# A change to a kernel

A Trainium2 kernel in Tile. Each change is traced through the code before it is run; then its result is given, and at the end why.

## The inputs

The reference program's inputs, by name, type and shape:

~~~text
L0_attn_x: float32 [2, 1024, 256]
L0_attn_Wq: float32 [256, 256]
L0_attn_Wk: float32 [256, 256]
L0_attn_Wv: float32 [256, 256]
L0_attn_Wp: float32 [256, 256]
L0_attn_bp: float32 [256]
L0_ffn_W_fc: float32 [1024, 256]
L0_ffn_W_proj: float32 [256, 1024]
L1_attn_wq_a: float32 [192, 256]
L1_attn_q_a_ln_w: float32 [192]
L1_attn_wq_b: float32 [3072, 192]
L1_attn_wkv_a: float32 [128, 256]
L1_attn_kv_a_ln_w: float32 [64]
L1_attn_wkv_b: float32 [4096, 64]
L1_attn_wo: float32 [256, 2048]
L1_ffn_w1: float32 [704, 256]
L1_ffn_w2: float32 [704, 256]
L1_ffn_w3: float32 [256, 704]
~~~

## The kernel

This version passes the check below. Parts that the changes do not touch are left out, as marked.

~~~python
from contextlib import ExitStack
import concourse.bass as bass
import concourse.tile as tile
from concourse import mybir
from concourse._compat import with_exitstack
from concourse.masks import make_identity
F32 = mybir.dt.float32
BF16 = mybir.dt.bfloat16
AF = mybir.ActivationFunctionType
ALU = mybir.AluOpType
AX = mybir.AxisListType
P = 128
B, S, E = 2, 1024, 256
NT = B * S // P
TB = S // P
KC = E // P
SC = 512
H0, D0 = 16, 16
HID0 = 1024
NH, NOPE, ROPE, VH = 16, 128, 64, 128
LQ, LKV = 192, 64
# ... lines 22 to 24 left out
HC1 = 6
HID1P = HC1 * P
QK_SCALE = (NOPE + ROPE) ** -0.5
MASKED = -3.0e38
@with_exitstack
def two_layers(ctx: ExitStack, tc: tile.TileContext, a: dict, out: bass.AP):
    nc = tc.nc
    x_d = a["x"].rearrange("(n p) e -> p n e", p=P)
    out_d = out.rearrange("b (n p) e -> p (b n) e", p=P)
    const = ctx.enter_context(tc.tile_pool(name="const", bufs=1))
    small = ctx.enter_context(tc.tile_pool(name="small", bufs=8))
    main = ctx.enter_context(tc.tile_pool(name="main", bufs=1))
    x_sb = main.tile([P, NT, E], F32, tag="x", name="x_sb")
    for g in range(4):
# ... lines 39 to 52 stand in the diff
    for key, v in (("ln", 1e-5), ("rms0", 1.1920929e-07), ("rms1", 1e-6)):
        eps[key] = const.tile([P, 1], F32, tag=f"eps_{key}", name=f"eps_{key}")
        nc.gpsimd.memset(eps[key], v)
    turn = [0]
    def copy_out(dst, src, scale=None):
        turn[0] += 1
        if turn[0] % 2:
            if scale is None:
                nc.vector.tensor_copy(dst, src)
            else:
                nc.vector.tensor_scalar(dst, src, scale, None, ALU.mult)
        else:
            nc.scalar.activation(dst, src, AF.Copy, scale=1.0 if scale is None else scale)
    def layernorm_T(scratch, xnT, ps_bank):
        mv = scratch.tile([P, NT, 2], F32, tag="ln_mv", name="ln_mv")
        rstd = scratch.tile([P, NT], F32, tag="ln_rstd", name="ln_rstd")
        for g in range(4):
            for n in range(4 * g, 4 * g + 4):
                st = small.tile([P, 6], F32, tag="ln_st", name="ln_st")
                nc.vector.bn_stats(st, x_sb[:, n, :])
# ... lines 73 to 75 left out
            nc.vector.reciprocal(r, r)
            for n in range(4 * g, 4 * g + 4, 2):
                pt = ps_bank("t")
                for k in range(2):
                    xn = scratch.tile([P, E], F32, tag="xn", name="xn")
                    nc.vector.tensor_scalar(
                        xn, x_sb[:, n + k, :], mv[:, n + k, 0:1], rstd[:, n + k : n + k + 1],
                        ALU.subtract, ALU.mult,
                    )
                    for kc in range(KC):
                        nc.tensor.transpose(
                            pt[:, (2 * kc + k) * P : (2 * kc + k + 1) * P],
                            xn[:, kc * P : (kc + 1) * P], ident,
                        )
                copy_out(
                    xnT[:, :, n * P : (n + 2) * P], pt.rearrange("p (c t) -> p c t", c=KC)
                )
    with ExitStack() as scope:
        w0 = scope.enter_context(tc.tile_pool(name="w0", bufs=1))
# ... lines 95 to 109 stand in the diff
        wp = w0.tile([P, KC, E], F32, tag="wp", name="wp")
        nc.gpsimd.dma_start(wp, a["wp"])
        bp = w0.tile([P, E], F32, tag="bp", name="bp")
        nc.gpsimd.dma_start(bp, a["bp"])
        wfc = w0.tile([P, KC, HID0], F32, tag="wfc", name="wfc")
        nc.gpsimd.dma_start(wfc, a["wfc"])
        wpr = w0.tile([P, HID0 // P, E], F32, tag="wpr", name="wpr")
        nc.gpsimd.dma_start(wpr, a["wpr"])
        half1 = w0.tile([P, P], BF16, tag="half1", name="half1")
        nc.gpsimd.memset(half1, 0.0)
        nc.gpsimd.memset(half1[0:64, 0:64], 1.0)
        nc.gpsimd.memset(half1[64:128, 64:128], 1.0)
        stage = []
        for i in range(3):
            t = l0.tile([P, H0, GC], F32, tag=f"stage{i}", name=f"stage{i}")
            nc.gpsimd.memset(t, 0.0 if i == 0 else 1.0)
            stage.append(t)
        nmx = []
        for k in range(2):
            t = l0.tile([P, TB, P], F32, tag=f"nmx{k}", name=f"nmx{k}")
            nc.gpsimd.memset(t, 0.0)
            nmx.append(t)
        xnT = main.tile([P, KC, B * S], F32, tag="xnT", name="xnT0")
        layernorm_T(l0t, xnT, ps_bank)
        for n in range(NT):
# ... lines 135 to 167 stand in the diff
                for kc in range(KC):
                    nc.tensor.matmul(
# ... lines 170 to 181 stand in the diff
            got = []
            for i in (1, 0, 2):
                st = stage[i]
                src = rows[b, i].rearrange("(j d) t -> d j t", d=D0)
# ... lines 186 to 192 stand in the diff
                got.append(t)
            heads[g] = got
        def turn_values(g, half):
# ... lines 196 to 369 stand in the diff
                        start=(kc == 0), stop=(kc == KC - 1),
                    )
                r = l0t.tile([P, SC], F32, tag="relu", name="relu")
                nc.scalar.activation(r, ph, AF.Relu)
                nc.vector.tensor_tensor(hT[:, hc, :], r, r, ALU.mult)
                sq = l0t.tile([P, SC], F32, tag="sq", name="sq")
                nc.gpsimd.tensor_tensor(sq, hT[:, hc, :], hT[:, hc, :], ALU.mult)
                nc.tensor.matmul(
                    pm[0:1, :], ones[:, 0:1], sq, start=(hc == 0), stop=(hc == NH0 - 1)
# ... lines 379 to 385 stand in the diff
                    start=True, stop=True,
                )
            rn = l0t.tile([P, 4], F32, tag="rn", name="rn")
# ... lines 389 to 395 stand in the diff
                        start=(hc == 0), stop=(hc == NH0 - 1),
                    )
                xt = x_sb[:, 4 * n + t, :]
                nc.vector.scalar_tensor_tensor(
                    xt, po[:, :E], rn[:, t : t + 1], xt, ALU.mult, ALU.add
                )
    with ExitStack() as scope:
        l1 = scope.enter_context(tc.tile_pool(name="l1", bufs=1))
        phase = ExitStack()
        l1t = phase.enter_context(tc.tile_pool(name="l1t", bufs=2))
        big = phase.enter_context(tc.tile_pool(name="big", bufs=3))
        dram = scope.enter_context(tc.tile_pool(name="dram1", bufs=1, space=bass.MemoryType.DRAM))
        ps = phase.enter_context(tc.tile_pool(name="ps", bufs=2, space=bass.MemoryType.PSUM))
        def big_tile(shape, name):
            return big.tile(shape, F32, tag="big", name=name)
        def ps_wide():
            return ps.tile([P, 2 * SC], F32, tag="wide", name="ps_wide")
        def ps_bank(tag):
            return ps.tile([P, SC], F32, tag=tag, name=f"ps_{tag}")
        wa = l1t.tile([P, KC, LQ + LKV + ROPE], F32, tag="wa", name="wa", bufs=1)
        nc.sync.dma_start(wa, a["wa"])
        w1 = l1t.tile([P, KC, HID1P], F32, tag="w1", name="w1", bufs=1)
        nc.scalar.dma_start(w1, a["w1"])
        w2 = l1t.tile([P, KC, HID1P], F32, tag="w2", name="w2", bufs=1)
        nc.gpsimd.dma_start(w2, a["w2"])
        w3 = l1t.tile([P, HC1, E], F32, tag="w3", name="w3", bufs=1)
        nc.scalar.dma_start(w3, a["w3"])
        cosk = l1t.tile([P, TB, 32], F32, tag="cosk", name="cosk", bufs=1)
        nc.sync.dma_start(cosk, a["cosk"])
        sink = l1t.tile([P, TB, 32], F32, tag="sink", name="sink", bufs=1)
        nc.sync.dma_start(sink, a["sink"])
        lnq = l1t.tile([RC, 2], F32, tag="lnq", name="lnq", bufs=1)
        nc.sync.dma_start(lnq, a["lnq"])
        lnkv = l1t.tile([P, LKV], F32, tag="lnkv", name="lnkv", bufs=1)
# ... lines 430 to 441 stand in the diff
        ckv = l1t.tile([P, NT, LKV + ROPE], F32, tag="ckv", name="ckv", bufs=1)
        ssq = l1t.tile([P, NT], F32, tag="ssq", name="ssq", bufs=1)
        ssk = l1t.tile([P, NT], F32, tag="ssk", name="ssk", bufs=1)
        for n in range(NT):
            pa = ps_bank("o")
            for kc in range(KC):
                nc.tensor.matmul(
                    pa[:, : LQ + LKV + ROPE], xnT[:, kc, n * P : (n + 1) * P], wa[:, kc, :],
                    start=(kc == 0), stop=(kc == KC - 1),
                )
            nc.vector.tensor_copy(qa[:, n, :], pa[:, :LQ])
            nc.vector.tensor_copy(ckv[:, n, :], pa[:, LQ : LQ + LKV + ROPE])
            jq = l1t.tile([P, LQ], F32, tag="sg", name="jq")
            nc.scalar.activation(jq, pa[:, :LQ], AF.Square, accum_out=ssq[:, n : n + 1])
            jk = l1t.tile([P, LKV], F32, tag="sg", name="jk")
            nc.scalar.activation(jk, pa[:, LQ : LQ + LKV], AF.Square, accum_out=ssk[:, n : n + 1])
        for ss, width in ((ssq, LQ), (ssk, LKV)):
            nc.scalar.activation(ss, ss, AF.Sqrt, bias=eps["rms1"], scale=1.0 / width)
            nc.vector.reciprocal(ss, ss)
        nc.vector.tensor_scalar(ssq, ssq, QK_SCALE, None, ALU.mult)
        def ternary1(w, key):
            n = w.shape[1]
            tot = small.tile([P, 1], F32, tag="tot", name="tot")
            nc.vector.tensor_reduce(tot, w, AX.X, ALU.add, apply_absolute_value=True)
            pt = ps_bank("t")
            nc.tensor.matmul(pt[:, 0:1], ones, tot, start=True, stop=True)
            th = small.tile([P, 2], F32, tag="th", name="th")
            nc.vector.tensor_scalar(
                th[:, 0:1], pt[:, 0:1], 1.0 / (HID1 * E), 1e-8, ALU.mult, ALU.add
            )
            nc.vector.tensor_scalar(th[:, 1:2], th[:, 0:1], -0.5, None, ALU.mult)
            nc.vector.tensor_scalar(th[:, 0:1], th[:, 0:1], 0.5, None, ALU.mult)
            neg = big_tile([P, n], f"neg_{key}")
            nc.gpsimd.tensor_scalar(neg, w, th[:, 1:2], None, ALU.is_lt)
            nc.vector.scalar_tensor_tensor(w, w, th[:, 0:1], neg, ALU.is_gt, ALU.subtract)
# ... lines 477 to 479 left out
        x1 = dram.tile([B * S, E], F32, tag="x1", name="x1")
        x1_d = x1.rearrange("(n p) e -> p n e", p=P)
        for n in range(B * S // SC):
            hid = big_tile([P, HC1, SC], f"hid_{n}")
            for hc in range(HC1):
                pw = ps_wide()
                for i, w in enumerate((w1, w2)):
                    for kc in range(KC):
                        nc.tensor.matmul(
                            pw[:, i * SC : (i + 1) * SC], w[:, kc, hc * P : (hc + 1) * P],
                            xnT[:, kc, n * SC : (n + 1) * SC],
                            start=(kc == 0), stop=(kc == KC - 1),
                        )
                sg = l1t.tile([P, SC], F32, tag="sg", name="sg")
                nc.scalar.activation(sg, pw[:, :SC], AF.Sigmoid)
                nc.vector.tensor_tensor(hid[:, hc, :], sg, pw[:, SC:], ALU.mult)
            for t in range(4):
                po = ps_bank("o")
                for hc in range(HC1):
                    nc.tensor.matmul(
                        po[:, :E], hid[:, hc, t * P : (t + 1) * P], w3[:, hc, :],
                        start=(hc == 0), stop=(hc == HC1 - 1),
                    )
                xt = x_sb[:, 4 * n + t, :]
                nc.vector.tensor_tensor(xt, xt, po[:, :E], ALU.add)
            nc.sync.dma_start(x1_d[:, 4 * n : 4 * n + 4, :], x_sb[:, 4 * n : 4 * n + 4, :])
        qnT = main.tile([RC, 2, B * S], F32, tag="xnT", name="qnT")
        for n in range(NT):
            nc.gpsimd.tensor_scalar(qa[:, n, :], qa[:, n, :], ssq[:, n : n + 1], None, ALU.mult)
        for n in range(0, NT, 4):
            for c in range(2):
                pt = ps_bank("t")
                for k in range(4):
                    nc.tensor.transpose(
                        pt[:RC, k * P : (k + 1) * P], qa[:, n + k, c * RC : (c + 1) * RC], ident
                    )
                nc.vector.tensor_scalar(
                    qnT[:, c, n * P : (n + 4) * P], pt[:RC, :], lnq[:, c : c + 1], None, ALU.mult
                )
        kv = l1t.tile([P, NT, LKV], F32, tag="kv", name="kv", bufs=1)
        for n in range(NT):
            nc.vector.scalar_tensor_tensor(
                kv[:, n, :], ckv[:, n, 0:LKV], ssk[:, n : n + 1], lnkv, ALU.mult, ALU.mult
# ... lines 523 to 525 left out
        for b in range(B):
            n0, n1 = b * TB, (b + 1) * TB
            even, odd = pe[:, n0:n1, :, 0], pe[:, n0:n1, :, 1]
            r = [l1t.tile([P, TB, 32], F32, tag=f"rk{i}", name=f"rk{i}", bufs=1) for i in range(4)]
            nc.gpsimd.tensor_tensor(r[0], even, cosk, ALU.mult)
            nc.gpsimd.tensor_tensor(r[1], odd, sink, ALU.mult)
            nc.gpsimd.tensor_tensor(r[2], odd, cosk, ALU.mult)
            nc.gpsimd.tensor_tensor(r[3], even, sink, ALU.mult)
            nc.gpsimd.tensor_tensor(ckv[:, n0:n1, LKV : LKV + 32], r[0], r[1], ALU.subtract)
            nc.gpsimd.tensor_tensor(ckv[:, n0:n1, LKV + 32 :], r[2], r[3], ALU.add)
        kT = l1.tile([P, B * S], F32, tag="kT", name="kT")
        for n in range(0, NT, 4):
            pt = ps_bank("t")
# ... lines 539 to 550 left out
        for p in range(NPAIR):
            t = {}
            for key, shape in (
                ("wbn", [P, 2, LQ]), ("wka", [P, 2, LKV]), ("wva", [P, 2, LKV]), ("wo", [P, 2, E]),
            ):
                t[key] = l1t.tile(shape, F32, tag=key, name=key)
                nc.sync.dma_start(t[key], a[key][:, 2 * p : 2 * p + 2, :])
            pm = ps_bank("t")
            for c in range(2):
                for hh in range(2):
                    at = c * P + hh * LKV
                    nc.tensor.matmul(
                        pm[:RC, at : at + LKV], t["wbn"][:, hh, c * RC : (c + 1) * RC],
                        t["wka"][:, hh, :], start=True, stop=True,
                    )
            copy_out(wm[:, :, p, :], pm[:RC, : 2 * P].rearrange("p (c h) -> p c h", c=2))
            pv = ps_bank("t")
            for hh in range(2):
                nc.tensor.matmul(
                    pv[hh * LKV : (hh + 1) * LKV, :E], t["wva"][:, hh, :], t["wo"][:, hh, :],
                    start=True, stop=True,
                )
            copy_out(wvo[:, p, :], pv[:, :E])
        phase.close()
        att = scope.enter_context(tc.tile_pool(name="att1", bufs=2))
        ps = scope.enter_context(tc.tile_pool(name="ps1", bufs=2, space=bass.MemoryType.PSUM))
        NH2 = NH // 2
        QP = NPAIR // 2
        def bank(tag):
            return ps.tile([P, SC], F32, tag=tag, name=f"ps_{tag}")
        blocks = [(b, i) for b in range(B) for i in reversed(range(TB))]
        qc, xt_in = {}, {}
        def query_half(b, i, g):
            tok = slice((b * TB + i) * P, (b * TB + i + 1) * P)
            box = {}
            def begin():
                if g == 0:
                    qc[b, i] = att.tile([P, 2, 2, QP, P], F32, tag="qc", name="qc")
                    for key in ("cosq", "sinq"):
                        box[key] = att.tile([P, P], F32, tag=key, name=key)
                        nc.sync.dma_start(box[key], a[key][:, i * P : (i + 1) * P])
                    qc[b, i, "trig"] = box
                box.update(qc[b, i, "trig"])
            def project(key, w):
                def f(r):
                    if r == 0:
                        box[key] = bank("t")
                    for c in range(2):
                        nc.tensor.matmul(
                            box[key][:, r * P : (r + 1) * P], w[:, c, QP * g + r, :], qnT[:, c, tok],
                            start=(c == 0), stop=(c == 1),
                        )
                return [lambda r=r: f(r) for r in range(QP)]
            def rotate():
                pw = box["pe"]
                cos, sin = (box[k].unsqueeze(1).to_broadcast([P, QP, P]) for k in ("cosq", "sinq"))
                t1 = att.tile([P, QP, P], F32, tag="t1", name="t1", bufs=1)
                nc.vector.tensor_tensor(t1, cos, pw.rearrange("p (r t) -> p r t", t=P), ALU.mult)
                t2 = att.tile([P, QP, P], F32, tag="t2", name="t2", bufs=1)
                for lo, hi in ((0, 64), (64, 0)):
                    nc.scalar.copy(t2[lo : lo + 64].rearrange("p r t -> p (r t)"), pw[hi : hi + 64])
                nc.gpsimd.tensor_tensor(t2, t2, sin, ALU.mult)
                for hh in range(2):
                    for x in range(2):
                        at = 64 * x + 32 * hh
                        nc.gpsimd.tensor_tensor(
                            qc[b, i][64 + 32 * x : 96 + 32 * x, g, hh], t1[at : at + 32],
                            t2[at : at + 32], ALU.add,
                        )
            def latent():
                for hh in range(2):
                    nc.scalar.copy(
                        qc[b, i][0:64, g, hh].rearrange("p r t -> p (r t)"),
                        box["lat"][64 * hh : 64 * hh + 64],
                    )
            return begin, project("pe", wpe), rotate, project("lat", wm), latent
        class Step:
            pass
        def new_step(b, i, g):
            s = Step()
            s.b, s.i, s.g = b, i, g
            s.nsb = 4 * (i + 1)
            s.pT = att.tile([P, 4 * TB, NH2, 32], F32, tag="pT", name="pT")
            s.rsum = att.tile([P, NH2], F32, tag="rsum", name="rsum")
            return s
        def scores(s, h, n0):
            w = P * (s.i + 1)
            n1 = min(n0 + SC, w)
            if n0 == 0:
                s.p = att.tile([P, S], F32, tag="p", name="p", bufs=4)
                s.nmax = None
            sc = bank("s")
            nc.tensor.matmul(
                sc[:, : n1 - n0], qc[s.b, s.i][:, s.g, h // QP, h % QP, :],
# ... lines 645 to 651 stand in the diff
            )
            s.nmax = nmax
            if n1 == w:
                p, rsum = s.p, s.rsum[:, h : h + 1]
                nc.scalar.activation(
                    p[:, :w], p[:, :w], AF.Exp, bias=nmax, scale=-1.0, accum_out=rsum
                )
        def turn_over(s, h, p):
            nc.vector.transpose(s.pT[:, : s.nsb, h, :], p[:, : 32 * s.nsb])
        def inverse(s):
            rinv = att.tile([P, NH2], F32, tag="rinv", name="rinv")
            nc.vector.reciprocal(rinv, s.rsum)
            rb = att.tile([P, QP, 2, 64], F32, tag="rb", name="rb")
            nc.gpsimd.tensor_copy(
                rb, rinv.rearrange("p (h r) -> p r h", h=2).unsqueeze(3).to_broadcast([P, QP, 2, 64])
            )
            s.rb = rb
        def inverse_T(s):
            pr = bank("t")
            for r in range(QP):
                nc.tensor.transpose(
                    pr[:, r * P : (r + 1) * P], s.rb[:, r].rearrange("p h d -> p (h d)"), ident
                )
            s.rT = att.tile([P, SC], F32, tag="rT", name="rT")
            nc.scalar.copy(s.rT, pr)
        def product(s, sb):
            if sb == 0:
                s.o = ps.tile([P, 4, SC], F32, tag="o", name="ps_o", bufs=1)
            for hh in range(2):
                for c in range(4):
                    nc.tensor.matmul(
                        s.o[64 * hh : 64 * hh + 64, c, : QP * 32],
                        vrep[32 * c : 32 * c + 32, s.b * 32 + sb, :],
                        s.pT[32 * c : 32 * c + 32, sb, QP * hh : QP * hh + QP, :],
                        start=(sb == 0), stop=(sb == s.nsb - 1), tile_position=(32 * c, 64 * hh),
                    )
        def normalize(s):
            s.xT = att.tile([P, QP, P], F32, tag="xT", name="xT", bufs=3)
            nc.vector.tensor_tensor(
                s.xT.rearrange("p r (c y) -> p r c y", c=4),
                s.o[:, :, : QP * 32].rearrange("p c (r y) -> p r c y", r=QP),
                s.rT.rearrange("p (r c y) -> p r c y", r=QP, c=4), ALU.mult,
            )
        def output(s0, s1):
            n = s0.b * TB + s0.i
            box = {}
            def f(r):
                if r == 0:
                    box["o"] = bank("t")
                    box["x"] = att.tile([P, E], F32, tag="xin", name="xin")
                    nc.sync.dma_start(box["x"], x1_d[:, n, :])
                nc.tensor.matmul(
                    box["o"][:, :E], (s0, s1)[r // QP].xT[:, r % QP, :], wvo[:, r, :],
                    start=(r == 0), stop=(r == NPAIR - 1),
                )
            def done():
                nc.vector.tensor_tensor(box["x"], box["x"], box["o"][:, :E], ALU.add)
                nc.sync.dma_start(out_d[:, n, :], box["x"])
            return [lambda r=r: f(r) for r in range(NPAIR)], done
        with tc.manual_schedule():
            for g in range(2):
                begin, pe_, rot, lat, copy = query_half(*blocks[0], g)
# ... lines 714 to 719 left out
                copy()
            steps = [(b, i, g) for b, i in blocks for g in range(2)]
            lag = []
            prev, older = None, None
            for at in range(len(steps) + 2):
                s = new_step(*steps[at]) if at < len(steps) else None
                side = [[] for _ in range(NH2 + 1)]
                late = [[] for _ in range(NH2 + 1)]
                if s is not None and s.g == 0:
                    nxt = blocks[at // 2 + 1] if at // 2 + 1 < len(blocks) else None
                if prev is not None:
                    late[1].append(lambda: inverse(prev))
                if s is not None and nxt is not None:
                    begin, pe_, rot, lat, copy = query_half(*nxt, s.g)
                    side[0] += [begin] + pe_
                    late[1].append(rot)
                    side[2] += lat
                    late[3].append(copy)
                if older is not None and older.g == 1:
                    ops, done = output(oldest, older)
                    side[1] += ops
                    late[2].append(done)
                if prev is not None:
                    n = prev.nsb
                    for sb in range(n):
                        side[2 + 6 * sb // n].append(lambda sb=sb: product(prev, sb))
# ... lines 746 to 760 left out
def _layout(i):
# ... lines 762 to 766 left out
    for key in ("q", "k", "v"):
# ... lines 768 to 773 left out
    wb = i["L1_attn_wq_b"].reshape(NH, NOPE + ROPE, LQ)
# ... lines 775 to 784 left out
    for key in ("w1", "w2"):
# ... lines 786 to 813 left out
~~~

## The check

Each version is built for the chip and then run in the instruction-level simulator with its race detector on. The run must end, and the outputs must be finite and agree with the reference within bounds. A version can fail by a data race, a semaphore race, a deadlock, NaN or inf, wrong values, a read of memory that it has not written, or a refusal by the build. The simulator fills memory that was never written with NaN and refuses most reads of bytes that still belong to an earlier tile. Tile gives a tile its slot at its first write; tiles of one tag take their slots in the order in which the code first writes them, while other ready work may be reordered; a deadlock over slots is found when the kernel is built.

## Change 1, to the kernel above

~~~diff
--- before.py
+++ after.py
@@ -39,14 +39,14 @@
         nc.sync.dma_start(x_sb[:, 4 * g : 4 * g + 4, :], x_d[:, 4 * g : 4 * g + 4, :])
     ident = const.tile([P, P], F32, tag="ident", name="ident")
     make_identity(nc, ident)
-    ident_b = const.tile([P, P], BF16, tag="ident_b", name="ident_b")
-    make_identity(nc, ident_b)
-    mask_b = const.tile([P, P], BF16, tag="mask_b", name="mask_b")
-    nc.gpsimd.memset(mask_b, 0.0)
+    maskz = const.tile([P, SC], BF16, tag="maskz", name="maskz")
+    nc.gpsimd.memset(maskz, 0.0)
     nc.gpsimd.affine_select(
-        out=mask_b, in_=mask_b, compare_op=ALU.is_ge, fill=MASKED, base=0,
+        out=maskz[:, SC - P :], in_=maskz[:, SC - P :], compare_op=ALU.is_ge, fill=MASKED, base=0,
         pattern=[[-1, P]], channel_multiplier=1,
     )
+    zeros = const.tile([P, 1], BF16, tag="zeros", name="zeros")
+    nc.gpsimd.memset(zeros, 0.0)
     ones = const.tile([P, P], F32, tag="ones", name="ones")
     nc.gpsimd.memset(ones, 1.0)
     eps = {}
@@ -95,15 +95,15 @@
         ps0 = scope.enter_context(tc.tile_pool(name="ps0", bufs=1, space=bass.MemoryType.PSUM))
         phase = ExitStack()
         l0 = phase.enter_context(tc.tile_pool(name="l0", bufs=1))
-        l0t = phase.enter_context(tc.tile_pool(name="l0t", bufs=2))
-        att = phase.enter_context(tc.tile_pool(name="att0", bufs=3))
         dram = phase.enter_context(tc.tile_pool(name="dram0", bufs=1, space=bass.MemoryType.DRAM))
+        first = ExitStack()
+        l0t = first.enter_context(tc.tile_pool(name="l0a", bufs=2))
         NG = 4 * B
         GC = 4 * D0
         def ps_pair():
-            return ps0.tile([P, 2, SC], F32, tag="w", name="ps_w", bufs=3)
-        def ps_bank(tag):
-            return ps0.tile([P, SC], F32, tag=tag, name=f"ps_{tag}")
+            return ps0.tile([P, 2, SC], F32, tag="s", name="ps_s", bufs=2)
+        def ps_bank(_=None):
+            return ps0.tile([P, SC], F32, tag="m", name="ps_m", bufs=3)
         wqkv = l0.tile([P, 3, KC, E], F32, tag="wqkv", name="wqkv")
         for i, key in enumerate(("wq", "wk", "wv")):
             nc.scalar.dma_start(wqkv[:, i], a[key])
@@ -135,33 +135,27 @@
             nc.gpsimd.tensor_tensor(x_sb[:, n, :], x_sb[:, n, :], bp, ALU.add)
         def ternary(w):
             n = w.shape[1]
-            wb = l0t.tile([P, n], BF16, tag="q_wb", name="q_wb", bufs=1)
+            wb = l0t.tile([P, n], BF16, tag="q_wb", name="q_wb")
             nc.scalar.copy(wb, w)
-            ab = l0t.tile([P, n], BF16, tag="q_ab", name="q_ab", bufs=1)
+            ab = l0t.tile([P, n], BF16, tag="q_ab", name="q_ab")
             nc.scalar.activation(ab, wb, AF.Abs)
-            tot = ps_bank("t")
+            tot = ps_bank()
             nc.tensor.matmul(tot[:, :n], half1, ab, start=True, stop=True)
-            sc = l0t.tile([P, n], BF16, tag="q_sc", name="q_sc", bufs=1)
+            sc = l0t.tile([P, n], BF16, tag="q_sc", name="q_sc")
             nc.vector.tensor_scalar(sc, tot[:, :n], 1.0 / 64, 1e-8, ALU.mult, ALU.max)
-            th = l0t.tile([P, n], F32, tag="q_th", name="q_th", bufs=1)
+            th = l0t.tile([P, n], F32, tag="q_th", name="q_th")
             nc.gpsimd.tensor_scalar(th, sc, 0.5 + 1.0 / 512, None, ALU.mult)
-            pos = l0t.tile([P, n], F32, tag="q_pos", name="q_pos", bufs=1)
+            pos = l0t.tile([P, n], F32, tag="q_pos", name="q_pos")
             nc.vector.tensor_tensor(pos, wb, th, ALU.is_gt)
-            neg = l0t.tile([P, n], F32, tag="q_neg", name="q_neg", bufs=1)
+            neg = l0t.tile([P, n], F32, tag="q_neg", name="q_neg")
             nc.vector.scalar_tensor_tensor(neg, th, -1.0, wb, ALU.mult, ALU.is_gt)
             nc.gpsimd.tensor_tensor(pos, pos, neg, ALU.subtract)
             nc.gpsimd.tensor_tensor(pos, pos, sc, ALU.mult)
             nc.gpsimd.tensor_tensor(pos, pos, w, ALU.subtract)
             nc.gpsimd.tensor_tensor(w, w, pos, ALU.add)
-        quant = [lambda c=c, h=h: ternary(wfc[:, c, h * SC : (h + 1) * SC]) for c in range(KC) for h in range(2)]
-        quant += [
-            lambda c=c: ternary(wpr[:, 2 * c : 2 * c + 2, :].rearrange("p c e -> p (c e)"))
-            for c in range(4)
-        ]
-        proj, rows = {}, {}
+        rows = {}
         def project(b, i, m):
-            if m == 0:
-                proj[b, i] = l0.tile([P, 2, S], F32, tag=f"proj{i}", name=f"proj{i}_{b}")
+            proj = l0.tile([P, S], F32, tag="proj", name=f"proj{i}_{b}_{m}", bufs=3)
             pw = ps_pair()
             for n in range(2):
                 at = b * S + n * SC
@@ -170,12 +164,20 @@
                         pw[:, n, :], wqkv[:, i, kc, m * P : (m + 1) * P],
                         xnT[:, kc, at : at + SC], start=(kc == 0), stop=(kc == KC - 1),
                     )
-            copy_out(
-                proj[b, i][:, m, :], pw.rearrange("p n s -> p (n s)"), 0.25 if i == 0 else None
-            )
+            copy_out(proj, pw.rearrange("p n s -> p (n s)"), 0.25 if i == 0 else None)
             if m == 0:
                 rows[b, i] = dram.tile([2 * P, S], F32, tag=f"rows{b}{i}", name=f"rows{b}{i}")
-            nc.sync.dma_start(rows[b, i][m * P : (m + 1) * P, :], proj[b, i][:, m, :])
+            nc.sync.dma_start(rows[b, i][m * P : (m + 1) * P, :], proj)
+        for i in (1, 0, 2):
+            for m in range(2):
+                project(0, i, m)
+        for c in range(KC):
+            for h in range(2):
+                ternary(wfc[:, c, h * SC : (h + 1) * SC])
+        for c in range(4):
+            ternary(wpr[:, 2 * c : 2 * c + 2, :].rearrange("p c e -> p (c e)"))
+        first.close()
+        l0t = phase.enter_context(tc.tile_pool(name="l0t", bufs=2))
         heads, values = {}, {}
         def gather(g):
             b, h4 = divmod(g, 4)
@@ -186,7 +188,7 @@
                 for c in range(4):
                     at = 256 * c + GC * h4
                     nc.sync.dma_start(st[32 * c : 32 * c + D0], src[:, :, at : at + GC])
-                t = l0t.tile([P, S], F32, tag=f"head{i}", name=f"head{i}_{g}", bufs=1 if i == 2 else 2)
+                t = l0t.tile([P, S], F32, tag=f"head{i}", name=f"head{i}_{g}", bufs=1 if i == 2 else 3)
                 (nc.vector if g == 0 and i < 2 else nc.gpsimd).tensor_copy(
                     t.rearrange("p (t j) -> p t j", j=H0), st.rearrange("p j t -> p t j")
                 )
@@ -196,174 +198,186 @@
             if half == 0:
                 values[g] = l0t.tile([P, TB, P], F32, tag="v", name=f"v_{g}")
             vT = heads[g][2]
-            pt = ps_bank("t")
+            pt = ps_bank()
             for j in range(4):
                 nc.tensor.transpose(
                     pt[:, j * P : (j + 1) * P], vT[:, (4 * half + j) * P : (4 * half + j + 1) * P], ident
                 )
-            copy_out(
-                values[g][:, 4 * half : 4 * half + 4, :], pt.rearrange("p (j d) -> p j d", d=P)
+            nc.scalar.copy(
+                values[g][:, 4 * half : 4 * half + 4, :].rearrange("p j d -> p (j d)"), pt
             )
         def quad(t, c, rows=32):
             return t[32 * c : 32 * c + rows]
-        def maxima(g):
+        MAXIMA = [(3, 0), (2, 0), (1, 0), (0, 0)] + [(i, 0) for i in range(4, 8)] + [
+            (i, SC) for i in (7, 6, 5, 4)
+        ]
+        WEIGHTS = [(0, j) for j in range(4)] + [(1, j) for j in range(8)]
+        WIDTH = [512, 384, 256, 128] + [512] * 4 + [512, 384, 256, 128]
+        def maxima(g, n, pair):
+            i, k0 = MAXIMA[n]
+            w = WIDTH[n]
             k, q, _ = heads[g]
-            nm = nmx[g % 2]
-            nm2 = l0t.tile([P, TB // 2, 4], F32, tag="nm2", name="nm2")
-            def step(i, half):
-                n = min(i + 1 - 4 * half, 4) * P
-                diagonal = i < 4 * half + 4
-                for cc in range(2):
-                    w = ps_pair()
-                    for c in (2 * cc, 2 * cc + 1):
-                        nc.tensor.matmul(
-                            w[:, c % 2, :n], quad(q, c, D0)[:, i * P : (i + 1) * P],
-                            quad(k, c, D0)[:, half * SC : half * SC + n],
-                            start=True, stop=not diagonal, tile_position=(32 * c, 0),
+            tiles = []
+            for c in pair:
+                t = ps_bank()
+                nc.tensor.matmul(
+                    t[:, :w], quad(q, c, D0)[:, i * P : (i + 1) * P], quad(k, c, D0)[:, k0 : k0 + w],
+                    start=True, stop=True, tile_position=(32 * c, 0),
+                )
+                tiles.append(t)
+            def reduce():
+                for c, t in zip(pair, tiles):
+                    dst = nmx[g % 2][:, i, 32 * c + D0 : 32 * c + D0 + 1]
+                    if k0 + w == (i + 1) * P:
+                        junk = l0t.tile([P, SC], F32, tag="junk", name="junk")
+                        nc.vector.tensor_tensor_reduce(
+                            junk[:, :w], t[:, :w], maskz[:, SC - w :], -1.0, dst if k0 else 3.0e38,
+                            ALU.add, ALU.min, dst,
                         )
-                    if diagonal:
-                        for c in range(2):
-                            nc.tensor.matmul(
-                                w[:, c, n - P : n], ident_b, mask_b, start=False, stop=True
-                            )
-                    if i >= 4 and half == 1:
-                        dst = nm2[:, i - 4, 2 * cc : 2 * cc + 2]
                     else:
-                        dst = nm[:, i, :].rearrange("p (c r) -> p c r", c=4)[:, 2 * cc : 2 * cc + 2, D0]
-                    nc.vector.tensor_reduce(dst, w[:, :, :n], AX.X, ALU.max, negate=True)
-            def finish():
-                m = nm[:, 4:, :].rearrange("p i (c r) -> p i c r", c=4)[:, :, :, D0]
-                nc.vector.tensor_tensor(m, m, nm2, ALU.min)
-                w = ps_pair()
-                for i in range(TB):
-                    nc.tensor.transpose(w[:, i // 4, (i % 4) * P : (i % 4 + 1) * P], nm[:, i, :], ident)
-                nc.vector.tensor_tensor(q, q, w.rearrange("p n s -> p (n s)"), ALU.add)
-            steps = []
-            for i in range(TB):
-                for half in range(i // 4 + 1):
-                    steps.append((min(i + 1 - 4 * half, 4), lambda i=i, half=half: step(i, half)))
-            steps.append((3, finish))
-            return steps
-        ctx_n = {}
-        def weigh(g):
-            b, h4 = divmod(g, 4)
+                        nc.vector.tensor_reduce(dst, t[:, :w], AX.X, ALU.max, negate=True)
+            return reduce
+        def finish(g, half):
+            q = heads[g][1][:, half * SC : (half + 1) * SC]
+            pt = ps_bank()
+            for i in range(4):
+                nc.tensor.transpose(pt[:, i * P : (i + 1) * P], nmx[g % 2][:, 4 * half + i, :], ident)
+            nc.vector.tensor_tensor(q, q, pt, ALU.add)
+        held, box, ctx_n = {}, {}, {}
+        def scores(g, n, pair):
+            iq, j = WEIGHTS[n]
             k, q, _ = heads[g]
-            v = values[g]
-            if h4 == 0:
-                ctx_n[b] = l0.tile([P, TB, E], F32, tag=f"ctx_n{b}", name=f"ctx_n{b}")
-            held, steps, box = {}, [], {}
-            def scores(iq, j):
-                i0 = max(j, 4 * iq)
-                n = (4 * iq + 4 - i0) * P
-                p = att.tile([P, 4, SC], F32, tag="p", name="p")
-                for cc in range(2):
-                    w = ps_pair()
-                    for c in (2 * cc, 2 * cc + 1):
-                        nc.tensor.matmul(
-                            w[:, c % 2, :n], quad(k, c, D0 + 1)[:, j * P : (j + 1) * P],
-                            quad(q, c, D0 + 1)[:, i0 * P : i0 * P + n],
-                            start=True, stop=True, tile_position=(32 * c, 0),
-                        )
-                    nc.scalar.activation(p[:, 2 * cc : 2 * cc + 2, :n], w[:, :, :n], AF.Exp)
+            w = WIDTH[n]
+            at = (4 * iq + 4) * P - w
+            if (g, n) not in held:
+                held[g, n] = l0t.tile([P, 4, SC], F32, tag="p", name="p", bufs=4)
+            p = held[g, n]
+            t = ps_pair()
+            for c in pair:
+                nc.tensor.matmul(
+                    t[:, c % 2, :w], quad(k, c, D0 + 1)[:, j * P : (j + 1) * P],
+                    quad(q, c, D0 + 1)[:, at : at + w],
+                    start=True, stop=True, tile_position=(32 * c, 0),
+                )
+            def weights():
+                nc.scalar.activation(p[:, pair[0] : pair[0] + 2, :w], t[:, :, :w], AF.Exp)
                 if j >= 4 * iq:
                     nc.gpsimd.affine_select(
-                        out=p[:, :, :P], in_=p[:, :, :P], compare_op=ALU.is_ge, fill=0.0, base=0,
-                        pattern=[[0, 4], [1, P]], channel_multiplier=-1,
-                    )
-                held[iq, j] = p, n
-            def product(iq, j):
-                p, n = held.pop((iq, j))
-                if j == 0:
-                    box["o"] = ps_bank("o")
-                for c in range(4):
-                    nc.tensor.matmul(
-                        quad(box["o"], c)[:, SC - n :], v[:, j, 32 * c : 32 * c + 32], p[:, c, :n],
-                        start=(j == 0), stop=(j == 4 * iq + 3), tile_position=(0, 32 * c),
-                    )
-            def close(iq):
-                o = l0t.tile([P, SC], F32, tag="oT", name="oT")
-                copy_out(o, box["o"])
-                pt = ps_bank("t")
-                for i in range(4):
-                    nc.tensor.transpose(pt[:, i * P : (i + 1) * P], o[:, i * P : (i + 1) * P], ident)
-                got = pt.rearrange("p (i c r) -> p i c r", i=4, c=4)
-                rinv = l0t.tile([P, 4, 4], F32, tag="rinv0", name="rinv0")
-                nc.vector.reciprocal(rinv, got[:, :, :, D0])
-                to = ctx_n[b][:, 4 * iq : 4 * iq + 4, :].rearrange("p i (c h d) -> p i c h d", c=4, h=4)
-                nc.vector.tensor_tensor(
-                    to[:, :, :, h4, :], got[:, :, :, :D0],
-                    rinv.unsqueeze(3).to_broadcast([P, 4, 4, D0]), ALU.mult,
-                )
-            for iq in range(2):
-                for j in range(4 * iq + 4):
-                    steps.append((min(4 * iq + 4 - j, 4), lambda iq=iq, j=j: scores(iq, j)))
-                    if j:
-                        steps.append((min(4 * iq + 5 - j, 4), lambda iq=iq, j=j: product(iq, j - 1)))
-                steps.append((1, lambda iq=iq: product(iq, 4 * iq + 3)))
-                steps.append((2, lambda iq=iq: close(iq)))
-            return steps
+                        out=p[:, pair[0] : pair[0] + 2, :P], in_=p[:, pair[0] : pair[0] + 2, :P],
+                        compare_op=ALU.is_ge, fill=0.0, base=0,
+                        pattern=[[0, 2], [1, P]], channel_multiplier=-1,
+                    )
+            return weights
+        def product(g, n, part):
+            iq, j = WEIGHTS[n]
+            w = WIDTH[n]
+            cut = w // 2 if w > 256 else w
+            lo, hi = ((0, cut), (cut, w))[part]
+            if lo == hi:
+                return
+            p = held[g, n]
+            if j == 0 and part == 0:
+                box["o"] = ps0.tile([P, SC], F32, tag="o", name="ps_o")
+            for c in range(4):
+                nc.tensor.matmul(
+                    quad(box["o"], c)[:, SC - w + lo : SC - w + hi],
+                    values[g][:, j, 32 * c : 32 * c + 32], p[:, c, lo:hi],
+                    start=(j == 0), stop=(j == 4 * iq + 3), tile_position=(0, 32 * c),
+                )
+        def take(g, iq):
+            box["oT", g, iq] = l0t.tile([P, SC], F32, tag="oT", name="oT")
+            nc.scalar.copy(box["oT", g, iq], box["o"])
+        def close(g, iq):
+            b, h4 = divmod(g, 4)
+            if iq == 0 and h4 == 0:
+                ctx_n[b] = l0.tile([P, TB, E], F32, tag=f"ctx_n{b}", name=f"ctx_n{b}")
+            o = box.pop(("oT", g, iq))
+            pt = ps_bank()
+            for i in range(4):
+                nc.tensor.transpose(pt[:, i * P : (i + 1) * P], o[:, i * P : (i + 1) * P], ident)
+            got = pt.rearrange("p (i c r) -> p i c r", i=4, c=4)
+            rinv = l0t.tile([P, 4, 4], F32, tag="rinv0", name="rinv0")
+            nc.vector.reciprocal(rinv, got[:, :, :, D0])
+            to = ctx_n[b][:, 4 * iq : 4 * iq + 4, :].rearrange("p i (c h d) -> p i c h d", c=4, h=4)
+            nc.vector.tensor_tensor(
+                to[:, :, :, h4, :], got[:, :, :, :D0],
+                rinv.unsqueeze(3).to_broadcast([P, 4, 4, D0]), ALU.mult,
+            )
         def project_out(b, i):
-            pt = ps_bank("t")
+            pt = ps_bank()
             for m in range(2):
                 nc.tensor.transpose(
                     pt[:, m * P : (m + 1) * P], ctx_n[b][:, i, m * P : (m + 1) * P], ident
                 )
             ctxT = l0t.tile([P, 2, P], F32, tag="ctxT", name="ctxT")
-            copy_out(ctxT, pt[:, : 2 * P].rearrange("p (m t) -> p m t", m=2))
-            po = ps_bank("t")
-            for m in range(2):
-                nc.tensor.matmul(
-                    po[:, :E], ctxT[:, m, :], wp[:, m, :], start=(m == 0), stop=(m == 1)
-                )
-            xt = x_sb[:, b * TB + i, :]
-            nc.vector.tensor_tensor(xt, xt, po[:, :E], ALU.add)
-        def merge(*lists):
-            total = [sum(c for c, _ in l) for l in lists]
-            done, at = [0.0] * len(lists), [0] * len(lists)
-            while any(at[n] < len(l) for n, l in enumerate(lists)):
-                n = min(
-                    (n for n, l in enumerate(lists) if at[n] < len(l)),
-                    key=lambda n: done[n] / total[n],
-                )
-                cost, f = lists[n][at[n]]
-                done[n] += cost
-                at[n] += 1
-                f()
-        for i in (1, 0, 2):
-            for m in range(2):
-                project(0, i, m)
-        gather(0)
-        turn_values(0, 0)
-        turn_values(0, 1)
-        merge(maxima(0))
-        for g in range(NG):
-            lists = [weigh(g)]
-            side = []
-            if g == 3:
-                for i in (1, 0, 2):
-                    for m in range(2):
-                        project(1, i, m)
-            if g + 1 < NG:
-                gather(g + 1)
-                lists.append(maxima(g + 1))
-                side += [(1, lambda h=h: turn_values(g + 1, h)) for h in range(2)]
-            if g % 4 == 0 and g:
-                side += [(1, lambda i=i: project_out(g // 4 - 1, i)) for i in range(TB)]
-            if g < 4:
-                side += [(1, quant.pop(0)) for _ in range(2)]
-            if side:
-                lists.append(side)
-            merge(*lists)
-        for i in range(TB):
-            project_out(B - 1, i)
+            nc.scalar.copy(ctxT.rearrange("p m t -> p (m t)"), pt[:, : 2 * P])
+            def rest():
+                po = ps_bank()
+                for m in range(2):
+                    nc.tensor.matmul(
+                        po[:, :E], ctxT[:, m, :], wp[:, m, :], start=(m == 0), stop=(m == 1)
+                    )
+                xt = x_sb[:, b * TB + i, :]
+                nc.vector.tensor_tensor(xt, xt, po[:, :E], ALU.add)
+            return rest
+        with tc.manual_schedule():
+            gather(0)
+            gather(1)
+            rest = None
+            for g in range(-1, NG + 1):
+                for n in range(12 if g < NG else 2):
+                    this, nxt = 0 <= g < NG, g + 1 < NG
+                    todo = []
+                    for a_, b_ in (((0, 1), (2, 3)), ((2, 3), (0, 1))):
+                        after = []
+                        if nxt:
+                            after.append(maxima(g + 1, n, a_))
+                        if this:
+                            after.append(scores(g, n, b_))
+                        for f in after:
+                            f()
+                        k = 12 * g + n - 2
+                        if 0 <= k < 12 * NG:
+                            product(k // 12, k % 12, a_[0] // 2)
+                            if a_[0] and k % 12 in (3, 11):
+                                take(k // 12, (k % 12) // 8)
+                    if n == 0 and 0 <= g and g + 2 < NG:
+                        gather(g + 2)
+                    if g == -1 and n % 2 == 0:
+                        project(1, (1, 0, 2)[n // 4], n // 2 % 2)
+                    if nxt and n == 6:
+                        finish(g + 1, 0)
+                    if this and n == 1:
+                        finish(g, 1)
+                    if (nxt or g == -1) and n in (8, 10):
+                        turn_values(g + 1, (n - 8) // 2)
+                    if this and n == 6:
+                        close(g, 0)
+                    if n == 1 and g > 0:
+                        done = g - 1
+                    if n == 2 and 0 < g < NG:
+                        close(g - 1, 1)
+                    if rest is not None:
+                        rest()
+                        rest = None
+                    if 4 <= g < 8 and n in (4, 9):
+                        at = 2 * (g - 4) + (n == 9)
+                        rest = project_out(0, at)
+            close(NG - 1, 1)
+            for i in range(TB):
+                f = project_out(B - 1, i)
+                if rest is not None:
+                    rest()
+                rest = f
+            rest()
         phase.close()
         l0t = scope.enter_context(tc.tile_pool(name="ffn0", bufs=2))
         NH0 = HID0 // P
         for n in range(B * S // SC):
             hT = l0t.tile([P, NH0, SC], F32, tag="hT", name=f"hT_{n}")
-            pm = ps_bank("o")
+            pm = ps0.tile([P, SC], F32, tag="o", name="ps_o")
             for hc in range(NH0):
-                ph = ps_bank("t")
+                ph = ps_bank()
                 for kc in range(KC):
                     nc.tensor.matmul(
                         ph, wfc[:, kc, hc * P : (hc + 1) * P], xnT[:, kc, n * SC : (n + 1) * SC],
@@ -379,7 +393,7 @@
                 )
             row = l0t.tile([1, SC], F32, tag="row", name="row")
             nc.vector.tensor_copy(row, pm[0:1, :])
-            pr = ps_bank("t")
+            pr = ps_bank()
             for t in range(4):
                 nc.tensor.matmul(
                     pr[:, t : t + 1], row[:, t * P : (t + 1) * P], ones[0:1, 0:1],
@@ -389,7 +403,7 @@
             nc.scalar.activation(rn, pr[:, 0:4], AF.Sqrt, bias=eps["rms0"], scale=1.0 / HID0)
             nc.vector.reciprocal(rn, rn)
             for t in range(4):
-                po = ps_bank("o")
+                po = ps_pair()[:, 0, :]
                 for hc in range(NH0):
                     nc.tensor.matmul(
                         po[:, :E], hT[:, hc, t * P : (t + 1) * P], wpr[:, hc, :],
@@ -430,12 +444,6 @@
         nc.sync.dma_start(lnkv, a["lnkv"])
         wpe = l1.tile([RC, 2, NPAIR, P], F32, tag="wpe", name="wpe")
         nc.gpsimd.dma_start(wpe, a["wpe"])
-        maskz = l1.tile([P, S], BF16, tag="maskz", name="maskz")
-        nc.gpsimd.memset(maskz, 0.0)
-        nc.gpsimd.affine_select(
-            out=maskz[:, S - P :], in_=maskz[:, S - P :], compare_op=ALU.is_ge, fill=MASKED, base=0,
-            pattern=[[-1, P]], channel_multiplier=1,
-        )
         xnT = main.tile([P, KC, B * S], F32, tag="xnT", name="xnT1")
         layernorm_T(l1t, xnT, ps_bank)
         qa = l1t.tile([P, NT, LQ], F32, tag="qa", name="qa", bufs=1)
@@ -645,7 +653,7 @@
                 kT[:, s.b * S + n0 : s.b * S + n1], start=True, stop=True,
             )
             nmax = small.tile([P, 1], F32, tag="nmax", name="nmax")
-            mask = maskz[:, S - (n1 - n0) :] if n1 == w else maskz[:, : n1 - n0]
+            mask = maskz[:, SC - (n1 - n0) :] if n1 == w else zeros.to_broadcast([P, n1 - n0])
             nc.vector.tensor_tensor_reduce(
                 s.p[:, n0:n1], sc[:, : n1 - n0], mask, -1.0, 3.0e38 if n0 == 0 else s.nmax,
                 ALU.add, ALU.min, nmax,
~~~

### Trace

1. The hunks in order.
 - Constants: `ident_b` and `mask_b` go. `maskz` becomes [P, 512] BF16 in `const`, with `zeros` [P, 1] added.
 - Pools: `att0` goes. `first` holds a short-lived `l0a`. PSUM tags become "s" (2 x 2 banks), "m" (3) and "o" (pool default 1).
 - `ternary` loses `bufs=1`. `quant` and `merge` go. `project` uses tag "proj" with 3 slots and is called for b=0 before `first.close()`.
 - `gather`: head0 and head1 go to 3 slots, head2 stays at 1.
 - `turn_values`, `maxima`, `finish`, `scores`, `product`, `take`, `close` and `project_out` are rewritten and run under `tc.manual_schedule()`, with `gather` running two groups ahead.
 - Feed-forward: `pm` from "o", `ph` and `pr` from "m", `po` from "s".
 - Layer 1: the old `maskz` is removed, and the mask operand becomes a slice of 512 columns or `zeros.to_broadcast`.

2. Mask constants. `maskz[:, SC - P :]` is columns 384 to 511, memset and then selected on gpsimd. The layer 1 mask slice is `SC - (n1 - n0)` with `n1 - n0` at most 512, so it stays in range. `zeros` is memset before use. No remaining printed line names `ident_b` or `mask_b`. Closed.

3. PSUM space. 2 x 2 + 3 + 1 = 8 banks, exactly the eight per partition. `layernorm_T` calls `ps_bank("t")`, and `ps_bank(_=None)` accepts that. Closed by the count.

4. SBUF during the attention phase, per partition. Main: `x_sb` 16 and `xnT` 16 KiB. w0: about 19. l0: `wqkv` 6, stages 12, `nmx` 8, `proj` 12, `ctx_n` 16. l0t: heads (3+3+1) x 4 = 28, `p` 4 x 8 = 32, `v` 8, `junk` 4, `oT` 4, `ctxT` 2. With constants this is near 190 KiB, against about 208 usable. No refusal is visible here.

5. `maxima`. Widths against blocks: n=0 is i=3, k0=0, w=512, and 0+512 = 4*128, so diagonal. n=4 is i=4, w=512, not 640, so a plain reduce. n=8 is i=7, k0=512, w=512, diagonal, seeded by `dst` written at n=7. n=11 is i=4, w=128, seeded from n=4. Each c has its own "m" tile, so two row tiles never share a bank at the same time. The Trainium skill's PSUM page makes that sharing the hazard, and it is absent here.

6. `finish`. `finish(g+1, 0)` at n=6 needs i=0..3, done at n=0..3. `finish(g, 1)` at n=1 of g needs i=4..7, done by n=11 of g-1. `scores` reads the second half of q from n=4 on. In order.

7. `gather` slots, as a question: which reads free head2 for the next group? `got` is appended for i in (1, 0, 2), so `vT = heads[g][2]` is tag head2, with `bufs=1 if i == 2 else 3`. The only readers of head2_g are the PE transposes of `turn_values(g, 0)` and `(g, 1)`. These stand at trip g-1, n=8 and n=10, by `if (nxt or g == -1) and n in (8, 10): turn_values(g + 1, ...)`.

8. First trip. `gather(0)` then `gather(1)` run before the loop. The gpsimd copy that first writes head2_1 needs the slot of head2_0, whose readers come at g=-1, n=8 and 10. Does anything before them need gpsimd? At g=-1 the code issues `maxima(0)`, `project(1, ...)` and `finish(0, 0)`: PE, vector, scalar and sync only. If the order is kept per engine, gpsimd merely stalls until n=10. If slots are handed out in the printed order across all engines, it is already stuck here.

9. Trip g=0. At n=0, after `scores(0, 0, ...)`, comes `if n == 0 and 0 <= g and g + 2 < NG: gather(g + 2)`, that is `gather(2)`. For g=2 every copy is on gpsimd. head1_2 and head0_2 take third slots. head2_2 needs the slot of head2_1, freed by `turn_values(1, 0)` and `(1, 1)` at g=0, n=8 and 10, both on PE.
 Now gpsimd after that copy: at n=1, `weights()` for (iq, j) = (0, 1) has `j >= 4 * iq`, so `nc.gpsimd.affine_select` on `p` is queued behind it. PE: at n=3, k=1, `product(0, 1, ...)` reads that `p`, so it waits for the affine_select.
 The transposes of `turn_values(1, 0)` stand behind that product on PE. The cycle: head2_2 copy waits for the n=10 transposes; those wait behind `product(0, 1)`; that waits for the affine_select; that waits behind the head2_2 copy.
 The PSUM page calls the gpsimd queue strict FIFO and says MATMULs start and complete in program order, so neither side passes at run time.

10. Could the scheduler lift the affine_select ahead of the copy? The block is inside `tc.manual_schedule()`, whose body is interleaved by hand with `side` and `late` lists in layer 1, so it is meant to keep the written order; its definition is not printed. Later trips repeat the pattern up to g=5; if the written order is kept, the cycle does not depend on timing.

11. The other tags for comparison. head0 and head1 with three slots: `gather(g+2)` at g, n=0 reuses group g-1, last read by `scores(g-1, 11)`. Good. `p` with 4 slots: a tile written at n is last read at n+2. `v` with 2: group g-1 is last read at g, n=1, and g+1 is written at n=8. `oT`: taken at n=5 and at n=1, closed one trip later. "o": taken at n=5 before the new write at n=6. Only head2 lacks slots.

12. `product`, a second suspicion. At j=0, w=512, cut=256: part 0 writes columns 0:256 with start, then part 1 writes 256:512 with start, into the same bank and quadrants. The Trainium skill's PSUM page says a first matmul clears the bits over the whole 2 KiB bank of the quadrants written. So the bits of 0:256 are clear afterwards. At j=1 of iq=0, part 0 covers 128:320 without start. Columns 128:256 are overwritten, so block 1 loses the keys of block 0. For iq=1, columns 0:256 lose j=0 likewise. On the chip that is finite and wrong, but it needs the kernel to run.

13. Remaining places. In `project_out`, `rest` runs a few trips later and `ctxT` has two slots. The feed-forward `po = ps_pair()[:, 0, :]` stays in one bank. `zeros.to_broadcast([P, n1 - n0])` is a step-0 read on VectorE. None fails on the printed lines.

14. Weighing. Two faults stand. The head2 cycle is certain if the written order is kept, and the build finds slot deadlocks before anything runs. The cleared written bits in `product` would matter only if the build succeeded. The forecast is a deadlock over the single head2 slot, with the fault in `product` as the fallback should the scheduler reorder inside the manual block.

Verdict before the run: it deadlocks (chance of passing: 4 in 100).

### Result

The version deadlocked.

~~~text
DeadlockException: Deadlock detected!
Tile head2_2_810 (needed by I-811, InstTensorCopy from kernel.py::192) is waiting for a slot of tag 'head2' of pool 'l0t' (bufs=1); all of that tag's slots are held by head2_1_519.
If the tiles on a line above must be live at the same time, raise bufs= for their tag or give some of them another tag.
  line 818, in kernel: with tile.TileContext(nc) as tc:
~~~

## Trying a fix

Step 9 found it: `head2_2_810`, needed by I-811, is the copy of `gather(2)`, and `head2_1_519` holds the one slot of `head2` in `l0t` (bufs=1). A second slot must outlast `turn_values(1, 1)`. Step 12's twice-started bank needs one whole-width start at `j == 0`.

~~~diff
--- before.py
+++ after.py
@@ -189,5 +189,5 @@
                     at = 256 * c + GC * h4
                     nc.sync.dma_start(st[32 * c : 32 * c + D0], src[:, :, at : at + GC])
-                t = l0t.tile([P, S], F32, tag=f"head{i}", name=f"head{i}_{g}", bufs=1 if i == 2 else 3)
+                t = l0t.tile([P, S], F32, tag=f"head{i}", name=f"head{i}_{g}", bufs=2 if i == 2 else 3)
                 (nc.vector if g == 0 and i < 2 else nc.gpsimd).tensor_copy(
                     t.rearrange("p (t j) -> p t j", j=H0), st.rearrange("p j t -> p t j")
@@ -272,5 +272,5 @@
             iq, j = WEIGHTS[n]
             w = WIDTH[n]
-            cut = w // 2 if w > 256 else w
+            cut = w // 2 if j and w > 256 else w
             lo, hi = ((0, cut), (cut, w))[part]
             if lo == hi:
~~~

With two slots, `gather(g + 2)` reuses head2 of group g, last read at trip g-1, n=10, so no copy waits for later work. The slot adds 4 KiB per partition, to about 190 of 208. At `j == 0` the whole 512 columns start together and part 1 returns, so no second start clears bits. Left over are the left-out lines and the in-place seed `dst` of `tensor_tensor_reduce`; neither shows a fault, so a pass is likely. Chance of passing: 84 in 100.

The patched version passed the check.

The build and the check pass, which confirms that two `head2` slots break the wait; it was not run on a chip. The second slot cures the deadlock at the cost of 4 KiB per partition; the `cut` line, which answers step 12's fault and not the deadlock, costs the split at j=0. No run tested the `cut` line alone. "needs one whole-width start" is too narrow: `start=(j == 0 and part == 0)` would clear the bits once and keep the split.

## Why change 1 failed

The deciding rules go together: by the check, a tile gets its slot at its first write, and a tag's slots are handed out in the written order; a tile holds its slot until its last access; and inside `tc.manual_schedule()` what is written behind a waiting instruction on its engine waits too. Before the change, `gather(g + 1)` came after the `turn_values(g, h)` calls, so one slot sufficed. The build stops while the instructions are being ordered, so no program exists and nothing reaches a chip.

The trace in hindsight. Step 9 decided it, with the right tile, slot and readers. Step 13 is false where it says "`rest` runs a few trips later": a `project_out` at n=4 or n=9 has its `rest()` called at n=5 or n=10, one trip later, and in the closing loop at the next i.

The result settles step 8's doubt: `head2_1` did get its slot, so its wait at g=-1 was passed. Step 10 rested on the unprinted `tc.manual_schedule()`; the message shows that no reordering saved this pair.

Step 12's second fault, the two `start=(j == 0)` halves in one bank, was never run, as the first result came at the build and the patched version leaves j=0 uncut. Its arithmetic holds: columns 128:256 for iq=0 and 0:256 for iq=1.

To carry over. When a loading step is moved to two groups ahead inside a hand-ordered loop, check for each tag it writes where the last read of the tile whose slot it reuses stands. If it stands before the new first write, the slot is enough. If it stands later, it must not wait for work queued behind that write: the copy into `head2_1` got its slot although its readers come later, while the copy into `head2_2` did not, since by step 9 its readers wait for such work.
